# Reordering the startup and per-block loads on the sync queue, splitting the row loads in two, and rearranging the per-tile work of ScalarE and VectorE in the projection phase

A Trainium2 kernel in raw Bass, reviewed for correctness before it was run.

## The reference

~~~python
import numpy as np
import jax
import jax.numpy as jnp
def _softmax(x, axis=-1):
    return jax.nn.softmax(x, axis=axis)
def _gelu(x):
    return jax.nn.gelu(x, approximate=True)
def _silu(x):
    return jax.nn.silu(x)
def _sigmoid(x):
    return jax.nn.sigmoid(x)
def _layernorm(x, axis=-1, eps=1e-05):
    m = jnp.mean(x, axis=axis, keepdims=True)
    v = jnp.var(x, axis=axis, keepdims=True)
    return (x - m) / jnp.sqrt(v + eps)
def _scatter_add(tgt, idx, src, axis=0):
    return tgt.at[idx].add(src)
def _segment_sum(src, seg, n):
    return jax.ops.segment_sum(src, seg, n)
kernel_name = 'mk_sandwich_d1_jaxref_r4_050e3d'
def setup_inputs(seed: int=0):
    np.random.seed(seed)
    _w = jnp.asarray
    def _L0_attn_setup():
        import jax, jax.numpy as jnp
        import numpy as np
        H = 1024
        D = H // 4
        key = jax.random.key(seed)
        k1, k2, k3, k4, k5 = jax.random.split(key, 5)
        x = jax.random.normal(k1, (4, 1024, H), dtype=jnp.float32)
        s_in = 1.0 / np.sqrt(H)
        Wqkv = jax.random.normal(k2, (H, 3 * D), dtype=jnp.float32) * s_in
        bqkv = jax.random.normal(k3, (3 * D,), dtype=jnp.float32) * 0.01
        Wo = jax.random.normal(k4, (D, H), dtype=jnp.float32) * (1.0 / np.sqrt(D))
        bo = jax.random.normal(k5, (H,), dtype=jnp.float32) * 0.01
        return {'x': x, 'Wqkv': Wqkv, 'bqkv': bqkv, 'Wo': Wo, 'bo': bo}
    _L0_attn_in = _L0_attn_setup()
    def _L0_ffn_setup():
        import jax, jax.numpy as jnp
        import numpy as np
        D = 1024
        F = 2752
        B, S = (4, 512)
        key = jax.random.key(seed)
        k_x, k_g, k_u, k_d = jax.random.split(key, 4)
        scale = 0.02
        return {'x': jax.random.normal(k_x, (B, S, D), dtype=jnp.float32), 'W_gate': jax.random.normal(k_g, (F, D), dtype=jnp.float32) * scale, 'W_up': jax.random.normal(k_u, (F, D), dtype=jnp.float32) * scale, 'W_down': jax.random.normal(k_d, (D, F), dtype=jnp.float32) * scale}
    _L0_ffn_in = _L0_ffn_setup()
    _d = {'L0_attn_x': _L0_attn_in['x'], 'L0_attn_Wqkv': _L0_attn_in['Wqkv'], 'L0_attn_bqkv': _L0_attn_in['bqkv'], 'L0_attn_Wo': _L0_attn_in['Wo'], 'L0_attn_bo': _L0_attn_in['bo'], 'L0_ffn_W_gate': _L0_ffn_in['W_gate'], 'L0_ffn_W_up': _L0_ffn_in['W_up'], 'L0_ffn_W_down': _L0_ffn_in['W_down']}
    _x0 = _d['L0_attn_x']
    _d['L0_attn_x'] = jax.random.normal(jax.random.fold_in(jax.random.key(seed), 1), (1, 2048, 1024), dtype=_x0.dtype)
    del _x0
    return _d
def reference(L0_attn_x, L0_attn_Wqkv, L0_attn_bqkv, L0_attn_Wo, L0_attn_bo, L0_ffn_W_gate, L0_ffn_W_up, L0_ffn_W_down):
    def _L0_attn_ref(x, Wqkv, bqkv, Wo, bo):
        import jax, jax.numpy as jnp
        import numpy as np
        H = 1024
        D = H // 4
        B, S, C = x.shape
        d = C // 4
        qkv = jnp.einsum('bsc,cf->bsf', x, Wqkv) + bqkv
        qkv = qkv.reshape(B, S, 3, d)
        q, k, v = (qkv[:, :, 0], qkv[:, :, 1], qkv[:, :, 2])
        scale = 1.0 / jnp.sqrt(jnp.float32(d)).astype(x.dtype)
        attn = jnp.einsum('bqd,bkd->bqk', q, k) * scale
        attn = jax.nn.softmax(attn, axis=-1)
        out = jnp.einsum('bqk,bkd->bqd', attn, v)
        return jnp.einsum('bqd,dc->bqc', out, Wo) + bo
    def _L0_ffn_ref(x, W_gate, W_up, W_down):
        import jax, jax.numpy as jnp
        import numpy as np
        D = 1024
        F = 2752
        B, S = (4, 512)
        out_shape = x.shape[:-1] + (W_down.shape[0],)
        xt = x.reshape(-1, x.shape[-1])
        up = xt @ W_up.T
        gate = jax.nn.silu(xt @ W_gate.T)
        y = gate * up @ W_down.T
        return y.reshape(out_shape)
    x = L0_attn_x
    x = x + _layernorm(_L0_attn_ref(_layernorm(x, axis=-1), L0_attn_Wqkv, L0_attn_bqkv, L0_attn_Wo, L0_attn_bo), axis=-1)
    x = x + _layernorm(_L0_ffn_ref(_layernorm(x, axis=-1), L0_ffn_W_gate, L0_ffn_W_up, L0_ffn_W_down), axis=-1)
    return x
_drawn_inputs = setup_inputs
def setup_inputs(seed=0):
    import zlib
    import numpy as np
    out = dict(_drawn_inputs(seed))
    spreads = {}
    factors = {}
    for name, (base, spread) in spreads.items():
        noise = np.random.default_rng([zlib.crc32(name.encode()), seed]).standard_normal(out[name].shape)
        drawn = base * np.exp(spread * noise) if base else spread * noise
        out[name] = jnp.asarray(drawn.astype(out[name].dtype))
    for name, factor in factors.items():
        out[name] = (out[name] * factor).astype(out[name].dtype)
    return out
~~~

## The kernel before

This version passed the check below.

Parts that the change does not touch are left out, as marked.

~~~python
import concourse.bass as bass
from concourse import mybir
F32 = mybir.dt.float32
F32R = mybir.dt.float32r
ACT = mybir.ActivationFunctionType
ALU = mybir.AluOpType
AX = mybir.AxisListType
P = 128
S = 2048
C = 1024
D = 256
F = 2752
EPS = 1e-5
BANK = 512
KC = C // P
KD = D // P
WT = 3 * KD
TILES = S // P
BLOCK = 512
TPB = BLOCK // P
BLOCKS = S // BLOCK
FULL = F // P
REST = F - FULL * P
HALF = C // BANK
ITEM = 2048
CPI = ITEM // BANK
DOWN = (FULL - 1) // CPI
UPS = FULL + 1
ITEMS = UPS + HALF * (DOWN + 1)
POOL_K = 3
DVE_K = KC - POOL_K
HIGH, LOW = 0, 1
assert 2 * REST == P and FULL == CPI * DOWN + 1 and ITEMS % 2 == 0
def transformer_block(nc, x, xt, wqkv, bqk, bv, wo, bo, wffn, out):
    KB = 1024
# ... lines 36 to 46 left out
    norm_rows = at("norm_rows", 128, [2, BLOCK])
    x_rows = at("x_rows", 136, [TPB, C])
    v_half = at("v_half", 152, [D])
    v_sum = at("v_sum", 153, [2, D])
# ... lines 51 to 81 left out
        return t
    bqk_sb = tiny("bqk_sb", [2 * KD])
    minus_half = tiny("minus_half", [1])
    eps = tiny("eps", [1])
    bank_max = tiny("bank_max", [4])
    row_max = tiny("row_max", [1])
    neg_max = tiny("neg_max", [1])
    bank_sum = tiny("bank_sum", [4])
    row_sum = tiny("row_sum", [1])
    inv_sum = tiny("inv_sum", [1])
    ps = nc.alloc_psum_tensor("ps", [P, 8, BANK], F32)
    x1_dram = nc.dram_tensor("x1_dram", [S, C], F32)
    stats_dram = nc.dram_tensor("stats_dram", [BLOCKS, 2, BLOCK], F32)
    sem = nc.alloc_semaphore
    class Norm:
        def __init__(self, name, places):
            self.places = places
            self.stats = tiny(name + "_stats", [places, 2, 6])
            self.moments = tiny(name + "_moments", [2, places])
            self.var_eps = tiny(name + "_var_eps", [places])
            self.rstd = tiny(name + "_rstd", [places])
            self.stats_done = sem(name + "_stats_done")
            self.moments_done = sem(name + "_moments_done")
            self.eps_added = sem(name + "_eps_added")
            self.rstd_done = sem(name + "_rstd_done")
    norm_x = Norm("norm_x", TPB)
    norm_a = Norm("norm_a", 1)
    norm_t = Norm("norm_t", TPB)
    norm_y = Norm("norm_y", TPB)
    ident_cleared, ident_ready, scalars_set = sem("ident_cleared"), sem("ident_ready"), sem("scalars_set")
    bqk_loaded, bv_loaded, bo_loaded = sem("bqk_loaded"), sem("bv_loaded"), sem("bo_loaded")
    wqkv_loaded = [sem(f"wqkv_loaded{m}") for m in range(WT)]
    wqkv_high, wqk_low, wv_low = sem("wqkv_high"), sem("wqk_low"), sem("wv_low")
    wo_loaded, wo_high, wo_low = sem("wo_loaded"), sem("wo_high"), sem("wo_low")
    x_loaded = [sem(f"x_loaded{i}") for i in range(TPB)]
    xn_done, xt_ready, xt_high, xt_low = sem("xn_done"), sem("xt_ready"), sem("xt_high"), sem("xt_low")
    rows_first_loaded, rows_loaded, xt_loaded = sem("rows_first_loaded"), sem("rows_loaded"), sem("xt_loaded")
    stats_stored, norm_rows_loaded = sem("stats_stored"), sem("norm_rows_loaded")
    xt_centred, xt_normed, v_halfway = sem("xt_centred"), sem("xt_normed"), sem("v_halfway")
    xt_centred_pool, xt_normed_pool = sem("xt_centred_pool"), sem("xt_normed_pool")
    qk_ready, q_copied, k_high, k_low = sem("qk_ready"), sem("q_copied"), sem("k_high"), sem("k_low")
    v_ready, v_halved, v_summed = sem("v_ready"), sem("v_halved"), sem("v_summed")
    v_high, v_low = sem("v_high"), sem("v_low")
    q_high, q_low, s_ready = sem("q_high"), sem("q_low"), sem("s_ready")
    bank_maxed, row_maxed, max_negated = sem("bank_maxed"), sem("row_maxed"), sem("max_negated")
    exp_done, sum_done, sum_inverted = sem("exp_done"), sem("sum_done"), sem("sum_inverted")
    pt_ready, pt_high, pt_low = sem("pt_ready"), sem("pt_high"), sem("pt_low")
    pv_ready, o_halved, o_ready = sem("pv_ready"), sem("o_halved"), sem("o_ready")
    ot_ready, ot_high, ot_low = sem("ot_ready"), sem("ot_high"), sem("ot_low")
    a_ready, a_copied, a_normed = sem("a_ready"), sem("a_copied"), sem("a_normed")
    x_res_loaded, x1_ready = sem("x_res_loaded"), sem("x1_ready")
    stored = sem("stored")
    w_loaded = [sem("w_loaded0"), sem("w_loaded1")]
    w_high, w_low, item_used = sem("w_high"), sem("w_low"), sem("item_used")
    t_loaded = [sem(f"t_loaded{i}") for i in range(TPB)]
    r_loaded = sem("r_loaded")
    x1n_done, x1t_ready = sem("x1n_done"), sem("x1t_ready")
    x1t_high, x1t_low = sem("x1t_high"), sem("x1t_low")
    gate_ready, silu_done, prod_done = sem("gate_ready"), sem("silu_done"), sem("prod_done")
    h_high, h_low, rest_split = sem("h_high"), sem("h_low"), sem("rest_split")
    y_ready, y_copied, y_normed, y_added = sem("y_ready"), sem("y_copied"), sem("y_normed"), sem("y_added")
    def cols(i, width=P):
        return bass.ds(i * width, width) if type(i) is not int else slice(i * width, (i + 1) * width)
    def three(pe, dst, stat, mov, first, last):
        pe.matmul(dst, stat(HIGH), mov(HIGH), start=first, stop=False)
        pe.matmul(dst, stat(HIGH), mov(LOW), start=False, stop=False)
        return pe.matmul(dst, stat(LOW), mov(HIGH), start=False, stop=last)
    SHORT = UPS + DOWN
    half_items = (0, SHORT, SHORT + 1)
    with nc.Block() as block:
        @block.sync
        def _(sp):
            for i in range(TPB):
                sp.dma_start(x_tile[:, i, :], x[i * P:(i + 1) * P, :]).then_inc(x_loaded[i], 16)
            def load_rows(b, dst, loaded):
                rows = x[b * BLOCK:(b + 1) * BLOCK, :].rearrange("(p i) c -> p i c", i=TPB)
                sp.dma_start(dst[:], rows).then_inc(loaded, 16)
            def load_wqkv(m):
                sp.dma_start(wqkv_raw[:, m, :, :], wqkv[m]).then_inc(wqkv_loaded[m], 16)
            def store_stats(b):
                sp.wait_ge(norm_x.rstd_done, b * TPB + TPB)
                for part, stat in ((0, norm_x.moments[:, 0, :]), (1, norm_x.rstd[:, :])):
                    sp.dma_start(stats_dram[b, part, :].rearrange("(p i) -> p i", i=TPB),
                                 stat).then_inc(stats_stored, 16)
            def block_normed(b):
                sp.wait_ge(xt_normed, b * DVE_K)
                sp.wait_ge(xt_normed_pool, b * POOL_K)
            def load_norm_rows(b):
                sp.wait_ge(stats_stored, b * 32)
                sp.dma_start(norm_rows[:], stats_dram[b].partition_broadcast(P)).then_inc(norm_rows_loaded, 16)
            def load_transposed(b, h):
                k = cols(h, KC // 2)
                sp.dma_start(xt_f32[:, k, :], xt[b, :, k, :]).then_inc(xt_loaded, 16)
            load_wqkv(0)
            load_wqkv(1)
            load_rows(1, rows_first, rows_first_loaded)
            sp.dma_start(bqk_sb[:], bqk[:, :]).then_inc(bqk_loaded, 16)
            sp.dma_start(bv_sb[:], bv[:, :]).then_inc(bv_loaded, 16)
            for m in range(2, WT):
                load_wqkv(m)
            load_rows(2, x_rows, rows_loaded)
            load_transposed(1, 0)
            store_stats(1)
            load_transposed(1, 1)
            load_norm_rows(1)
            for b in range(2, BLOCKS):
                store_stats(b)
                block_normed(b - 1)
                load_norm_rows(b)
                if b < BLOCKS - 1:
                    load_rows(b + 1, x_rows, rows_loaded)
                sp.wait_ge(xt_low, b * (2 * TPB))
                for h in (0, 1):
                    load_transposed(b, h)
            block_normed(BLOCKS - 1)
            sp.dma_start(wo_raw[:], wo[:, :, :]).then_inc(wo_loaded, 16)
            sp.wait_ge(v_low, TILES)
            sp.dma_start(bo_sb[:], bo[:, :]).then_inc(bo_loaded, 16)
            def load_item(s, slot):
                if type(s) is int and s in half_items:
                    sp.dma_start(w_raw[:, slot, 0:ITEM // 2], wffn[s, :, 0:ITEM // 2]).then_inc(w_loaded[slot], 16)
                else:
                    sp.dma_start(w_raw[:, slot, :], wffn[s, :, :]).then_inc(w_loaded[slot], 16)
            def load_residual(t):
                sp.dma_start(x_res[:], x[bass.ds(t * P, P), :]).then_inc(x_res_loaded, 16)
            def store_x1(t):
                sp.wait_ge(x1_ready, t + 1)
                sp.dma_start(x1_dram[bass.ds(t * P, P), :], x1_tile[:]).then_inc(stored, 16)
            def next_residual(t):
                sp.wait_ge(stored, t * 16 + 16)
                load_residual(t + 1)
            load_residual(0)
            load_item(0, 0)
            load_item(1, 1)
            with sp.Fori(0, TILES - TPB) as t:
                store_x1(t)
                next_residual(t)
            def load_t(b, i):
                sp.dma_start(t_tile[:, i, :], x1_dram[bass.ds(b * BLOCK + i * P, P), :]).then_inc(t_loaded[i], 16)
            def load_r(b, i):
                sp.dma_start(t_tile[:, i, :], x1_dram[bass.ds(b * BLOCK + i * P, P), :]).then_inc(r_loaded, 16)
            def tick(b, s, slot):
                sp.wait_ge(w_low, b * (2 * ITEMS) + s * 2 + 2)
                load_item((s + 2) % ITEMS if type(s) is int else s + 2, slot)
            tick(0, 0, 0)
            tick(0, 1, 1)
            sp.wait_ge(q_low, TILES)
            for i in range(TPB):
                load_t(0, i)
            with sp.Fori(TILES - TPB, TILES - 1) as t:
                store_x1(t)
                next_residual(t)
            store_x1(TILES - 1)
            sp.wait_ge(stored, 16 * TILES)
            def up(b, post):
                if post is not None:
                    sp.wait_ge(x1t_ready, b * (2 * TPB) + 2 * TPB)
                    for i in range(TPB):
                        load_r(post, i)
                    tick(b, 0, 0)
                    tick(b, 1, 1)
                if post is not None:
                    with sp.Fori(0, TPB) as i:
                        tick(b, i * 2 + 2, 0)
                        tick(b, i * 2 + 3, 1)
                        sp.wait_ge(y_added, post * TPB + i + 1)
                        sp.dma_start(out[bass.ds(post * BLOCK + i * P, P), :], y_tile[:, i, :]).then_inc(stored, 16)
                with sp.Fori(0 if post is None else TPB, FULL // 2) as p:
                    tick(b, p * 2 + 2, 0)
                    tick(b, p * 2 + 3, 1)
            def down(b, more):
                if more:
                    sp.wait_ge(x1t_ready, b * (2 * TPB) + 2 * TPB)
                    for i in range(TPB):
                        load_t(b + 1, i)
                else:
                    for i in range(TPB):
                        load_r(b, i)
                for s in range(UPS, ITEMS if more else ITEMS - 2):
                    tick(b, s, s % 2)
            up(0, None)
            with sp.Fori(0, BLOCKS - 1) as b:
                down(b, True)
                up(b + 1, b)
            down(BLOCKS - 1, False)
# ... lines 267 to 275 left out
        def _(pool):
# ... lines 277 to 298 left out
            def norm_share(b):
                pool.wait_ge(xt_loaded, b * 32)
                pool.wait_ge(norm_rows_loaded, b * 16)
                for j in range(POOL_K):
                    k = DVE_K + j
                    pool.tensor_tensor(xt_f32[:, k, :], xt_f32[:, k, :], norm_rows[:, 0, :],
                                       ALU.subtract).then_inc(xt_centred_pool, 1)
                for j in range(POOL_K):
                    k = DVE_K + j
                    pool.wait_ge(xt_centred_pool, b * POOL_K + (j + 1 - POOL_K))
                    pool.tensor_tensor(xt_f32[:, k, :], xt_f32[:, k, :], norm_rows[:, 1, :],
                                       ALU.mult).then_inc(xt_normed_pool, 1)
            for n in range(2 * TPB):
                rstd(norm_x, n, n % TPB)
            for d in range(KD):
                pool.wait_ge(wqkv_high, 2 * KD + d + 1)
                pool.tensor_tensor(wv[:, :, LOW, cols(d)], wqkv_raw[:, 2 * KD + d, :, :],
                                   wv[:, :, HIGH, cols(d)].bitcast(F32), ALU.subtract).then_inc(wv_low, 1)
            with pool.Fori(1, BLOCKS - 1) as b:
                norm_share(b)
                for i in range(TPB):
                    rstd(norm_x, b * TPB + (TPB + i), i)
            norm_share(BLOCKS - 1)
            with pool.Fori(0, TILES - 3) as t:
                rstd(norm_a, t, 0)
                sum_x1(t)
            rstd(norm_t, 0, 0)
            rstd(norm_t, 1, 1)
            rstd(norm_a, TILES - 3, 0)
            sum_x1(TILES - 3)
            rstd(norm_t, 2, 2)
            rstd(norm_t, 3, 3)
            for t in (TILES - 2, TILES - 1):
                rstd(norm_a, t, 0)
                sum_x1(t)
            def outputs(b):
                with pool.Fori(0, TPB) as i:
                    rstd(norm_y, b * TPB + i, 0)
                    sum_y(b, i)
            with pool.Fori(0, BLOCKS - 1) as b:
                for i in range(TPB):
                    rstd(norm_t, b * TPB + (TPB + i), i)
                outputs(b)
            for i in range(TPB):
                rstd(norm_y, (BLOCKS - 1) * TPB + i, i)
        @block.scalar
        def _(act):
            def split_wqkv(m):
                act.wait_ge(wqkv_loaded[m], 16)
                if m < 2 * KD:
                    dst = wqk[:, HIGH, :, cols(m)]
                else:
                    dst = wv[:, :, HIGH, cols(m - 2 * KD)]
                act.copy(dst, wqkv_raw[:, m, :, :]).then_inc(wqkv_high, 1)
            def xt_group(n, i, g):
                act.wait_ge(xt_ready, n * 2 + (g + 1))
                act.copy(xn_t[:, HIGH, 4 * g:4 * g + 4, cols(i)],
                         ps[:, 6 + g, :].rearrange("p (k t) -> p k t", k=4)).then_inc(xt_high, 1)
            def xt_piece(n, i, g):
                if g == 0:
                    act.wait_ge(v_halfway, n + 1)
                else:
                    act.wait_ge(v_ready, n + 1)
                act.copy(xn_t[:, HIGH, 4 * g:4 * g + 4, cols(i)],
                         xt_f32[:, 4 * g:4 * g + 4, cols(i)]).then_inc(xt_high, 1)
            def qk_out(b):
                for m in range(2 * KD):
                    act.wait_ge(qk_ready, b * (2 * KD) + (m + 1))
                    d = m % KD
                    if m < KD:
                        act.activation(q_t[:, d, cols(b, BLOCK)], ps[:, m, :], ACT.Identity,
                                       bias=bqk_sb[:, m:m + 1]).then_inc(q_copied, 1)
                    else:
                        act.activation(k_t[:, d, HIGH, cols(b, BLOCK)], ps[:, m, :], ACT.Identity,
                                       bias=bqk_sb[:, m:m + 1]).then_inc(k_high, 1)
            def v_out(n, i):
                act.wait_ge(v_summed, n + 1)
                act.copy(v[:, n, HIGH, :], v_sum[:, i % 2, :]).then_inc(v_high, 1)
            for i in range(TPB):
                xt_group(i, i, 0)
                xt_group(i, i, 1)
                if i == 0:
                    split_wqkv(0)
            for m in range(1, WT):
                split_wqkv(m)
            act.wait_ge(bqk_loaded, 16)
            act.wait_ge(norm_x.stats_done, 2 * 2 * TPB)
            with act.Fori(0, BLOCKS - 1) as b:
                qk_out(b)
                act.wait_ge(xt_normed, b * DVE_K + DVE_K)
                act.wait_ge(xt_normed_pool, b * POOL_K + POOL_K)
                for i in range(TPB):
                    xt_piece(b * TPB + i, i, 0)
                    if i > 0:
                        v_out(b * TPB + (i - 1), i - 1)
                    xt_piece(b * TPB + i, i, 1)
                v_out(b * TPB + (TPB - 1), TPB - 1)
            act.wait_ge(wo_loaded, 16)
            act.wait_ge(xt_low, 2 * TILES)
            act.copy(wo_sb[:, HIGH, :, :], wo_raw[:]).then_inc(wo_high, 1)
            qk_out(BLOCKS - 1)
            def q_split(t):
                if type(t) is not int or t > 0:
                    act.wait_ge(s_ready, t * 4)
                else:
                    act.wait_ge(q_copied, KD * BLOCKS)
                act.copy(q_tile[:, HIGH, :, :], q_t[:, :, cols(t)]).then_inc(q_high, 1)
            def split_item_high(b, s, slot, pair=None):
                whole = not (type(s) is int and s in half_items)
                pair = s // 2 if pair is None else pair
                act.wait_ge(w_loaded[slot], b * (16 * ITEMS // 2) + pair * 16 + 16)
                n = ITEM // 2
                if whole:
                    for p in (0, 1):
                        act.copy(w_sb[:, slot, HIGH, p * n:(p + 1) * n], w_raw[:, slot, p * n:(p + 1) * n]).then_inc(w_high, 1)
                else:
                    act.copy(w_sb[:, slot, HIGH, 0:n], w_raw[:, slot, 0:n]).then_inc(w_high, 2)
            def ot_split(t):
                act.wait_ge(ot_ready, t + 1)
                act.copy(o_t[:, HIGH, :, :], ps[:, 7, 0:D].rearrange("p (k t) -> p k t", k=KD)).then_inc(ot_high, 1)
            def pt_split(t, g, bank):
                act.wait_ge(pt_ready, t * 4 + (g + 1))
                act.copy(probs_t[:, HIGH, 4 * g:4 * g + 4, :],
                         ps[:, bank, :].rearrange("p (k t) -> p k t", k=4)).then_inc(pt_high, 1)
            def exponentials(t):
                act.wait_ge(max_negated, t + 1)
                for g in range(4):
                    act.activation(probs[:, cols(g, BANK)], ps[:, g, :], ACT.Exp, bias=neg_max[:],
                                   scale=float(D) ** -0.5, accum_out=bank_sum[:, g:g + 1]).then_inc(exp_done, 1)
            def o_out(t):
                act.wait_ge(sum_inverted, t + 1)
                act.wait_ge(pv_ready, t + 1)
                act.activation(o_half[:], ps[:, 6, D:2 * D], ACT.Copy, scale=inv_sum[:]).then_inc(o_halved, 1)
            def attend(t, item=None):
                inner = type(t) is not int
                if inner or t >= 2:
                    ot_split(t - 2)
                for g in range(4):
                    pt_split(t - 1, g, 4 + g % 2)
                if inner or t < TILES - 1:
                    q_split(t + 1)
                exponentials(t)
                if item is not None:
                    split_item_high(0, item, item)
                o_out(t - 1)
            q_split(0)
            first = (BLOCKS - 1) * TPB
            v_out(first, 0)
            q_split(1)
            exponentials(0)
            for i in range(1, TPB):
                v_out(first + i, i)
            attend(1, 0)
            attend(2, 1)
            with act.Fori(3, TILES - 1) as t:
                attend(t)
            attend(TILES - 1)
            def x1t_tile(n, i):
                for g in (0, 1):
                    act.wait_ge(x1t_ready, n * 2 + (g + 1))
                    act.copy(x1n_t[:, HIGH, 4 * g:4 * g + 4, cols(i)],
                             ps[:, 2 * (i % 2) + g, :].rearrange("p (k t) -> p k t", k=4)).then_inc(x1t_high, 1)
            last = TILES - 1
            pt_split(last, 0, 0)
            pt_split(last, 1, 1)
            ot_split(last - 1)
            pt_split(last, 2, 2)
            pt_split(last, 3, 3)
            x1t_tile(0, 0)
            x1t_tile(1, 1)
# ... lines 469 to 471 left out
            def tick(b, s, slot, pair=None):
                act.wait_ge(item_used, b * ITEMS + s)
                if type(s) is int and s == ITEMS - 1:
                    split_item_high(b + 1, 0, 0)
                else:
                    split_item_high(b, s + 1, 1 - slot, pair)
            def silu(b, c, slot):
# ... lines 479 to 485 left out
            def up(b, first):
                if first:
                    ot_split(TILES - 1)
                else:
                    tick(b, 0, 0)
                tick(b, 1, 1)
# ... lines 492 to 499 left out
            def down(b, more):
# ... lines 501 to 506 left out
                        x1t_tile(b * TPB + (s - UPS - 1 + TPB), s - UPS - 1)
                    if s == SHORT + 1:
                        act.wait_ge(stored, b * (16 * TPB) + 16 * TILES)
                        for i in range(TPB):
                            y_out(i, 0, TPB + i)
                for i in range(TPB):
                    if i < TPB - 1:
                        act.wait_ge(y_ready, b * (TPB - 1) + (i + 1))
                    else:
                        act.wait_ge(item_used, b * ITEMS + ITEMS)
                    y_out(i, 1, i)
            up(0, True)
            with act.Fori(0, BLOCKS - 1) as b:
                down(b, True)
                up(b + 1, False)
            down(BLOCKS - 1, False)
        @block.vector
        def _(dve):
            def row_stats(norm, i, src):
                for h in range(HALF):
                    dve.bn_stats(norm.stats[:, i, h, :], src[:, cols(h, BANK)]).then_inc(norm.stats_done, 1)
            def stats_in(norm, n):
                dve.wait_ge(norm.stats_done, n * 2 + 2)
            def moments(norm, i):
                dve.bn_aggr(norm.moments[:, :, i], norm.stats[:, i, :, :]).then_inc(norm.moments_done, 1)
            def normed(norm, n, i, src, done):
                dve.wait_ge(norm.rstd_done, n + 1)
                dve.tensor_scalar(src, src, norm.moments[:, 0, i:i + 1], norm.rstd[:, i:i + 1],
                                  ALU.subtract, ALU.mult).then_inc(done, 1)
            def low(dst, src, high):
                return dve.tensor_tensor(dst, src, high.bitcast(F32), ALU.subtract)
            def x_stats(i):
                dve.wait_ge(x_loaded[i], 16)
                row_stats(norm_x, i, x_tile[:, i, :])
            def x_normed(n, i):
                normed(norm_x, n, i, x_tile[:, i, :], xn_done)
            def split_wqk(m):
                dve.wait_ge(wqkv_high, m + 1)
                low(wqk[:, LOW, :, cols(m)], wqkv_raw[:, m, :, :], wqk[:, HIGH, :, cols(m)]).then_inc(wqk_low, 1)
            def xt_group(n, i, g):
                dve.wait_ge(xt_high, n * 2 + (g + 1))
                k = slice(4 * g, 4 * g + 4)
                low(xn_t[:, LOW, k, cols(i)], ps[:, 6 + g, :].rearrange("p (k t) -> p k t", k=4),
                    xn_t[:, HIGH, k, cols(i)]).then_inc(xt_low, 1)
            def centre(b, k):
                dve.tensor_tensor(xt_f32[:, k, :], xt_f32[:, k, :], norm_rows[:, 0, :],
                                  ALU.subtract).then_inc(xt_centred, 1)
            def scale(b, k):
                dve.wait_ge(xt_centred, b * DVE_K + (k + 1 - DVE_K))
                dve.tensor_tensor(xt_f32[:, k, :], xt_f32[:, k, :], norm_rows[:, 1, :],
                                  ALU.mult).then_inc(xt_normed, 1)
            def xt_piece(n, i, g):
                dve.wait_ge(xt_high, n * 2 + (g + 1))
                k = slice(4 * g, 4 * g + 4)
                low(xn_t[:, LOW, k, cols(i)], xt_f32[:, k, cols(i)], xn_t[:, HIGH, k, cols(i)]).then_inc(xt_low, 1)
            def k_split(b):
                for d in range(KD):
                    dve.wait_ge(k_high, b * KD + (d + 1))
                    m = KD + d
                    dve.scalar_tensor_tensor(out=k_t[:, d, LOW, cols(b, BLOCK)], in0=ps[:, m, :],
                                             scalar=bqk_sb[:, m:m + 1],
                                             in1=k_t[:, d, HIGH, cols(b, BLOCK)].bitcast(F32),
                                             op0=ALU.add, op1=ALU.subtract).then_inc(k_low, 1)
            def v_add(n, i):
                dve.wait_ge(v_ready, n + 1)
                bank = ps[:, 4 + i % 2, :]
                dve.tensor_tensor(v_half[:], bank[:, D:2 * D], bv_sb[:], ALU.add).then_inc(v_halved, 1)
                dve.wait_ge(v_halved, n + 1)
                dve.tensor_tensor(v_sum[:, i % 2, :], bank[:, 0:D], v_half[:], ALU.add).then_inc(v_summed, 1)
            def v_split(n, i):
                dve.wait_ge(v_high, n + 1)
                low(v[:, n, LOW, :], v_sum[:, i % 2, :], v[:, n, HIGH, :]).then_inc(v_low, 1)
            def project(b, more):
                if more:
                    dve.wait_ge(rows_loaded, b * 16 + 16)
                    dve.wait_ge(norm_x.moments_done, b * TPB + 2 * TPB)
                    for i in range(TPB):
                        row_stats(norm_x, i, x_rows[:, i, :])
                    stats_in(norm_x, b * TPB + (3 * TPB - 1))
                dve.wait_ge(xt_loaded, b * 32 + 32)
                dve.wait_ge(norm_rows_loaded, b * 16 + 16)
                centre(b + 1, 0)
                if more:
                    for i in range(TPB):
                        moments(norm_x, i)
                for k in range(1, DVE_K):
                    centre(b + 1, k)
                for k in range(DVE_K):
                    scale(b + 1, k)
                k_split(b)
                for i in range(TPB):
                    xt_piece(b * TPB + (TPB + i), i, 0)
                    if i > 0:
                        v_split(b * TPB + (i - 1), i - 1)
                    if i < TPB - 1:
                        v_add(b * TPB + i, i)
                    xt_piece(b * TPB + (TPB + i), i, 1)
                v_add(b * TPB + (TPB - 1), TPB - 1)
                v_split(b * TPB + (TPB - 1), TPB - 1)
            x_stats(0)
            stats_in(norm_x, 0)
            moments(norm_x, 0)
            for i in range(1, TPB):
                x_stats(i)
                stats_in(norm_x, i)
                moments(norm_x, i)
                x_normed(i - 1, i - 1)
                if i > 1:
                    xt_group(i - 2, i - 2, 0)
                    xt_group(i - 2, i - 2, 1)
            split_wqk(0)
            x_normed(TPB - 1, TPB - 1)
            for i in (TPB - 2, TPB - 1):
                xt_group(i, i, 0)
                xt_group(i, i, 1)
            split_wqk(1)
            dve.wait_ge(rows_first_loaded, 16)
            for i in range(TPB):
                row_stats(norm_x, i, rows_first[:, i, :])
                if i == TPB // 2:
                    split_wqk(2)
                stats_in(norm_x, TPB + i)
                moments(norm_x, i)
            split_wqk(3)
            dve.wait_ge(bqk_loaded, 16)
            dve.wait_ge(bv_loaded, 16)
            with dve.Fori(0, BLOCKS - 2) as b:
                project(b, True)
            project(BLOCKS - 2, False)
            dve.wait_ge(wo_high, 1)
            low(wo_sb[:, LOW, :, :], wo_raw[:], wo_sb[:, HIGH, :, :]).then_inc(wo_low, 1)
            k_split(BLOCKS - 1)
            def q_split(t):
                dve.wait_ge(q_high, t + 1)
                low(q_tile[:, LOW, :, :], q_t[:, :, cols(t)], q_tile[:, HIGH, :, :]).then_inc(q_low, 1)
            def split_item_low(b, s, slot):
                whole = not (type(s) is int and s in half_items)
                n = ITEM // 2
                for p in ((0, 1) if whole else (0,)):
                    dve.wait_ge(w_high, b * (2 * ITEMS) + s * 2 + (p + 1))
                    part = slice(p * n, (p + 1) * n)
                    low(w_sb[:, slot, LOW, part], w_raw[:, slot, part],
                        w_sb[:, slot, HIGH, part]).then_inc(w_low, 1 if whole else 2)
            def invert_sum(t):
                dve.wait_ge(exp_done, t * 4 + 4)
                dve.reduce_sum(row_sum[:], bank_sum[:], AX.X).then_inc(sum_done, 1)
                dve.wait_ge(sum_done, t + 1)
                dve.reciprocal(inv_sum[:], row_sum[:]).then_inc(sum_inverted, 1)
            def ot_split(t):
                dve.wait_ge(ot_high, t + 1)
                low(o_t[:, LOW, :, :], ps[:, 7, 0:D].rearrange("p (k t) -> p k t", k=KD),
                    o_t[:, HIGH, :, :]).then_inc(ot_low, 1)
            def maximum(t, g):
                dve.wait_ge(s_ready, t * 4 + (g + 1))
                dve.reduce_max(bank_max[:, g:g + 1], ps[:, g, :], AX.X).then_inc(bank_maxed, 1)
                if g == 3:
                    dve.wait_ge(bank_maxed, t * 4 + 4)
                    dve.reduce_max(row_max[:], bank_max[:], AX.X).then_inc(row_maxed, 1)
                    dve.wait_ge(row_maxed, t + 1)
                    dve.tensor_scalar(neg_max[:], row_max[:], -float(D) ** -0.5, None,
                                      ALU.mult).then_inc(max_negated, 1)
            def pt_split(t, g, bank):
                dve.wait_ge(pt_high, t * 4 + (g + 1))
                k = slice(4 * g, 4 * g + 4)
                low(probs_t[:, LOW, k, :], ps[:, bank, :].rearrange("p (k t) -> p k t", k=4),
                    probs_t[:, HIGH, k, :]).then_inc(pt_low, 1)
            def a_out(t, h):
                dve.wait_ge(a_ready, t * 2 + (h + 1))
                dve.tensor_tensor(x1_tile[:, cols(h, BANK)], ps[:, 4 + h, :], bo_sb[:, cols(h, BANK)],
                                  ALU.add).then_inc(a_copied, 1)
            def a_stats(t):
# ... lines 678 to 778 left out
            def tick(b, s, slot):
                if type(s) is int and s == ITEMS - 1:
                    split_item_low(b + 1, 0, 0)
                else:
                    split_item_low(b, s + 1, 1 - slot)
            def hidden(b, c, slot):
# ... lines 785 to 807 left out
            def up(b, post):
                if post is None:
                    ot_split(last)
                else:
                    tick(b, 0, 0)
                tick(b, 1, 1)
                hidden_rest(b)
                if post is None:
# ... lines 816 to 820 left out
                    a_norm(last)
                else:
                    with dve.Fori(0, TPB) as i:
                        tick(b, i * 2 + 2, 0)
# ... lines 825 to 830 left out
                        y_norm(post, i)
                with dve.Fori(0 if post is None else TPB, FULL // 2) as p:
                    tick(b, p * 2 + 2, 0)
                    hidden(b, p * 2, 1)
# ... lines 835 to 886 left out
        def _(pe):
# ... lines 888 to 973 left out
            def attend(t):
# ... lines 975 to 986 left out
                if older:
                    pe.wait_ge(ot_low, t - 1)
                else:
                    pe.wait_ge(v_low, TILES)
                for g in range(4):
# ... lines 992 to 1027 left out
            def up(b, post):
# ... lines 1029 to 1038 left out
                def gate_up(c, slot, older):
                    if older:
                        pe.wait_ge(prod_done, b * UPS + c)
                    for part in (0, 1):
                        pe.wait_ge(w_low, b * (2 * ITEMS) + c * 2 + (part + 3))
                        for k in range(KC):
                            last = three(pe, ps[:, 2 * slot + part, :],
                                         lambda p: w_sb[:, slot, p, cols(part * KC + k)],
                                         lambda p: x1n_t[:, p, k, :], k == 0, k == KC - 1)
                        last.then_inc(item_used if part else gate_ready, 1)
                if post is not None:
                    pe.wait_ge(y_copied, post * (2 * TPB) + 2 * TPB)
# ... lines 1051 to 1103 left out
def kernel(**inputs):
# ... lines 1105 to 1119 left out
    for h in range(HALF):
        part = down[:, h * BANK:(h + 1) * BANK]
        first = short + 2 if h else UPS
        for j in range(DOWN):
            wffn[first + j] = chunks(part[j * CPI * P:(j + 1) * CPI * P]).reshape(P, -1)
# ... lines 1125 to 1139 left out
    args = [nc.dram_tensor(name, value.shape, mybir.dt.from_np(value.dtype), kind="ExternalInput").ap()
            for name, value in arrays.items()]
    args.append(nc.dram_tensor("out", (S, C), F32, kind="ExternalOutput").ap())
# ... lines 1143 to 1146 left out
~~~

## The change

The change shortens the projection phase. The transposed activations of block 1 are fetched whole before the row tiles of block 2, and each row load into `x_rows` is cut into halves so that the small statistics store does not queue behind a long transfer. ScalarE starts splitting the first four column chunks as soon as VectorE has normalised them, and waits for the Pool share only before the second group. VectorE drains the V accumulators of a tile before it makes the low parts of the next block's activations.

~~~diff
--- before.py
+++ after.py
@@ -152,11 +152,11 @@
         @block.sync
         def _(sp):
             for i in range(TPB):
                 sp.dma_start(x_tile[:, i, :], x[i * P:(i + 1) * P, :]).then_inc(x_loaded[i], 16)
-            def load_rows(b, dst, loaded):
+            def load_rows(b, dst, loaded, i0=0, i1=TPB):
                 rows = x[b * BLOCK:(b + 1) * BLOCK, :].rearrange("(p i) c -> p i c", i=TPB)
-                sp.dma_start(dst[:], rows).then_inc(loaded, 16)
+                sp.dma_start(dst[:, i0:i1, :], rows[:, i0:i1, :]).then_inc(loaded, 16)
             def load_wqkv(m):
                 sp.dma_start(wqkv_raw[:, m, :, :], wqkv[m]).then_inc(wqkv_loaded[m], 16)
             def store_stats(b):
                 sp.wait_ge(norm_x.rstd_done, b * TPB + TPB)
@@ -178,19 +178,21 @@
             sp.dma_start(bqk_sb[:], bqk[:, :]).then_inc(bqk_loaded, 16)
             sp.dma_start(bv_sb[:], bv[:, :]).then_inc(bv_loaded, 16)
             for m in range(2, WT):
                 load_wqkv(m)
-            load_rows(2, x_rows, rows_loaded)
             load_transposed(1, 0)
+            load_transposed(1, 1)
+            load_rows(2, x_rows, rows_loaded, 0, TPB // 2)
             store_stats(1)
-            load_transposed(1, 1)
+            load_rows(2, x_rows, rows_loaded, TPB // 2, TPB)
             load_norm_rows(1)
             for b in range(2, BLOCKS):
                 store_stats(b)
                 block_normed(b - 1)
                 load_norm_rows(b)
                 if b < BLOCKS - 1:
-                    load_rows(b + 1, x_rows, rows_loaded)
+                    for i in (0, TPB // 2):
+                        load_rows(b + 1, x_rows, rows_loaded, i, i + TPB // 2)
                 sp.wait_ge(xt_low, b * (2 * TPB))
                 for h in (0, 1):
                     load_transposed(b, h)
             block_normed(BLOCKS - 1)
@@ -385,13 +387,14 @@
             act.wait_ge(norm_x.stats_done, 2 * 2 * TPB)
             with act.Fori(0, BLOCKS - 1) as b:
                 qk_out(b)
                 act.wait_ge(xt_normed, b * DVE_K + DVE_K)
-                act.wait_ge(xt_normed_pool, b * POOL_K + POOL_K)
                 for i in range(TPB):
                     xt_piece(b * TPB + i, i, 0)
                     if i > 0:
                         v_out(b * TPB + (i - 1), i - 1)
+                    else:
+                        act.wait_ge(xt_normed_pool, b * POOL_K + POOL_K)
                     xt_piece(b * TPB + i, i, 1)
                 v_out(b * TPB + (TPB - 1), TPB - 1)
             act.wait_ge(wo_loaded, 16)
             act.wait_ge(xt_low, 2 * TILES)
@@ -577,9 +580,9 @@
                 dve.wait_ge(v_high, n + 1)
                 low(v[:, n, LOW, :], v_sum[:, i % 2, :], v[:, n, HIGH, :]).then_inc(v_low, 1)
             def project(b, more):
                 if more:
-                    dve.wait_ge(rows_loaded, b * 16 + 16)
+                    dve.wait_ge(rows_loaded, b * 32 + 32)
                     dve.wait_ge(norm_x.moments_done, b * TPB + 2 * TPB)
                     for i in range(TPB):
                         row_stats(norm_x, i, x_rows[:, i, :])
                     stats_in(norm_x, b * TPB + (3 * TPB - 1))
@@ -594,13 +597,13 @@
                 for k in range(DVE_K):
                     scale(b + 1, k)
                 k_split(b)
                 for i in range(TPB):
-                    xt_piece(b * TPB + (TPB + i), i, 0)
                     if i > 0:
                         v_split(b * TPB + (i - 1), i - 1)
                     if i < TPB - 1:
                         v_add(b * TPB + i, i)
+                    xt_piece(b * TPB + (TPB + i), i, 0)
                     xt_piece(b * TPB + (TPB + i), i, 1)
                 v_add(b * TPB + (TPB - 1), TPB - 1)
                 v_split(b * TPB + (TPB - 1), TPB - 1)
             x_stats(0)
~~~

## The check

The check is the build for the chip, then a run in the instruction-level simulator with its race detector on. The run must end, and the outputs must be finite and agree with the reference within bounds. The ways it can end:

A. it passes
B. a data race: two accesses to the same memory (SBUF, PSUM or DRAM) that nothing orders, a PSUM bank conflict among them
C. a semaphore race: a wait that different increments can meet, or an increment or clear that is not ordered with a wait and can change what the wait sees
D. deadlock or hang: instructions wait on each other for ever, whether the build finds the cycle, the simulator stops, or the run times out
E. NaN or inf turns up in an output or on the way
F. wrong values: finite, but they differ from the reference by more than the check allows
G. a read of memory that was never written or still holds another tile's data, or an access out of bounds
H. the build refuses the kernel: no space, an operand or instruction that the hardware rules do not allow, or a check of the builder such as low-precision accumulation
I. the chip stops the program with an error

## The review, before the run

**`rows_loaded` counts.** The semaphore has one waiter, `project(b, True)` for b = 0 and 1, which now waits for `b * 32 + 32`.
- Before the loop, `load_rows(2, ...)` is issued twice, giving 32. At b = 2 the loop issues block 3 twice, giving 64. At b = 3 nothing is issued.
- The waits are 32 and 64, each the full total of what can be in flight.
- The Trainium skill's page "DMA: Bandwidth & Descriptors" warns about two transfers sharing one semaphore when a wait can pass on partial counts. Here no third transfer can start early. Block 3 follows `store_stats(2)`, which needs `rstd_done` at 12 and therefore the statistics of block 2.
- That same chain orders the reuse of `x_rows` after `row_stats`.

**Slices.** `dst[:, i0:i1, :]` and `rows[:, i0:i1, :]` are both [128, 2, 1024] for a half. The defaults keep `rows_first` whole.

**Startup cycle.** The second half of block 2 sits behind `store_stats(1)`, which needs eight `rstd` results. Their moments come from VectorE's prologue, before `project(0)` waits for 32. There is no cycle.

**Earlier `load_transposed(1, 1)`.** This transfer used to follow a wait on `rstd_done` at 8 and now follows none.
- If the upper 8 KB of `xt_f32` shared bytes with a startup buffer, that wait was its protection. The address lines are not shown, so this place deserves the least trust.
- `load_transposed(1, 0)` was already unguarded.
- ScalarE waits for `norm_x.stats_done` at 16 before `qk_out`. This suggests that `rows_first` lies under `q_t`, `k_t` or `v`. Those are live together with `xt_f32`, so they cannot share its bytes.
- The rows now take the same "half, stats store, half" form, which points to queue timing as the reason for the old order.
- An overlap with `x_tile` or `wqkv_raw` cannot be excluded from the text.
- `xt_loaded` still reaches 32 for block 1.

**Later wait on `xt_normed_pool`.** `DVE_K` is 5 and Pool owns chunks 5 to 7.
- Group 0 reads `4 * g:4 * g + 4`, chunks 0 to 3, covered by `xt_normed`.
- Group 1 reads 4 to 7. For i = 0 the `else` branch waits immediately before it, and later tiles inherit the wait.
- VectorE's group 1 reads Pool's chunks only after `xt_high`, which ScalarE raises after that wait.
- The reload of `xt_f32` still follows `block_normed` and `xt_low`.

**New VectorE order.** Tile i now runs `v_split(i-1)`, `v_add(i)`, piece 0, piece 1.
- `v_split(i-1)` needs `v_high`. ScalarE raises it after its piece (i, 0), which needs `v_halfway`, and after `v_summed` of i-1, which VectorE raised in the previous trip.
- `v_add(i)` needs `v_ready`. PE computes that tile from the old block's `xn_t`, so no low part of the new block should be required for it. The PE code is elided, but its bank 4 or 5 can only depend on the `v_add` of i-2, which is earlier.
- ScalarE's piece (i, 1) also waits only for PE. No cycle appears. The last tile still ends with `v_add(3)`, `v_split(3)`.

**Buffers in that loop.**
- `v_half` is rewritten after `v_split(i-1)` has waited for `v_high`, which follows the previous `v_summed`.
- `v_sum[:, i % 2, :]` is rewritten after both readers of tile i-2.
- `xn_t` LOW is overwritten only after `xt_high`, hence after PE's `v_halfway` or `v_ready`. The `xt_low` increments keep their order.
- PSUM banks 4 and 5 keep the same readers and the same `v_ready` wait.

**Numerics.** No operand or rounding step changes.

Chances: A 0.88, B 0.05, C 0.01, D 0.02, E 0.01, F 0.01, G 0.01, H 0.01, I 0.00.

Forecast: A.

## The result

The version passed the check.

## An earlier try

An earlier version of this change failed with a data race:

~~~text
RaceCondition: Single-core race (core 0)
WRITE(v_half_59) without proper synchronization with prior op READ(v_half_59) which is DVE instruction #66, but this WRITE is only synchronized with DVE instructions through #65.
Prior Instruction I-1648 : DVE TensorTensor wait:S[v_halved]>=R[DVE_tmp_1643] out=[dt.float32@v_sum_60_set:[[512, 128], [1, 256]]] in=[dt.float32@ps_set+2048:[[4096, 128], [1, 256]], dt.float32@v_half_59_set:[[256, 128], [1, 256]]] op=AluOpType.add  update:S[v_summed]++1
Current Instruction I-1664 : DVE TensorTensor wait:S[v_ready]>=R[DVE_tmp_1661] out=[dt.float32@v_half_59_set:[[256, 128], [1, 256]]] in=[dt.float32@ps_set+2816:[[4096, 128], [1, 256]], dt.float32@bv_sb_61_set:[[256, 128], [1, 256]]] op=AluOpType.add  update:S[v_halved]++1
~~~

From that version to this one:

~~~diff
--- before.py
+++ after.py
@@ -592,23 +592,23 @@
                 if more:
                     for i in range(TPB):
                         moments(norm_x, i)
                 for k in range(1, DVE_K):
                     centre(b + 1, k)
                 for k in range(DVE_K):
                     scale(b + 1, k)
                 k_split(b)
                 for i in range(TPB):
+                    if i > 0:
+                        v_split(b * TPB + (i - 1), i - 1)
                     if i < TPB - 1:
                         v_add(b * TPB + i, i)
                     xt_piece(b * TPB + (TPB + i), i, 0)
-                    if i > 0:
-                        v_split(b * TPB + (i - 1), i - 1)
                     xt_piece(b * TPB + (TPB + i), i, 1)
                 v_add(b * TPB + (TPB - 1), TPB - 1)
                 v_split(b * TPB + (TPB - 1), TPB - 1)
             x_stats(0)
             stats_in(norm_x, 0)
             moments(norm_x, 0)
             for i in range(1, TPB):
                 x_stats(i)
                 stats_in(norm_x, i)
~~~

## Which parts matter

Each of these was run through the same check:

- the change without its part at lines 192 to 389 (from `load_rows(b + 1, x_rows, rows_loaded)`) of the kernel before: deadlocked ("DeadlockException: Deadlock detected! / simulate(): machine quiescent with 39 timeline(s) still parked — deadlock: /   core 0 I-147: parked on SemWait { wait: SyncWait { sync_type: semaphore, id: 103, ant_name: Some("norm_x_rstd_done"), wait_mode: sem_ge_imm, wait_value: Some(16), wait_reg: None }, receive_overhead_ns: 0 }")
- the change without its part at lines 581 to 581 (from `dve.wait_ge(rows_loaded, b * 16 + 16)`) of the kernel before: failed with a semaphore race ("SemaphoreRace: DVE (I-5365) waits for semaphore $143 rows_loaded >= 16, which can be met by SP (I-128) (incremented it to 16) and also by SP (I-132) (incremented it to 32): on hardware the wait may pass after either.")

## Why

**`v_half` in the projection loop.** VectorE writes this single buffer in the first add of `v_add` and reads it in the second. The next tile's first add writes it again, after waiting only for `v_ready`, which PE raises.

The order comes from the line above. `v_split(b * TPB + (i - 1), i - 1)` runs `dve.wait_ge(v_high, n + 1)`. ScalarE raises `v_high` in `v_out` after `act.wait_ge(v_summed, n + 1)`, and `v_summed` is the increment of the add that reads `v_half`. When `v_add` of tile i starts, VectorE has therefore been told that the read of tile i-1 finished.

The earlier try decides this. It ran `v_add(i)` first and `v_split(i-1)` two calls later. The detector reported a WRITE of `v_half_59` against a READ by DVE instruction #66, "only synchronized with DVE instructions through #65".

The operands date it. The reader takes `ps_set+2048`, which is bank 4. The writer takes `ps_set+2816`, which is columns 256 onward of bank 5. In the earlier order tile 2 to tile 3 had `v_split(2)` in between, so bank 4 followed by bank 5 is tile 0 followed by tile 1.

The `xt_high` waits in between did not help, because ScalarE runs `v_out(0)` after tile 0's two pieces and after piece (1, 0). Nor did `v_ready` of tile 1 carry it.

**`rows_loaded`.** Two halves per block give 32, then 64. The waits are `b * 32 + 32` for b = 0 and 1. Both sides had to change.
- With the old wait kept, the run failed with a semaphore race: `rows_loaded >= 16` could be met by SP I-128 or by I-132. `store_stats(1)` between the two halves does not wait for the first half to land.
- With the loop's load put back to one transfer, and the old place of ScalarE's Pool wait restored with it, the run deadlocked. Before the loop the count is 32. SP's b = 2 trip adds 16, making 48, then its b = 3 trip parks in `store_stats(3)` on `norm_x.rstd_done` at 16.
- Pool can raise the last four of those only after block 3's moments. VectorE produces them in `project(1, True)`, after its wait for 64. The count stays at 48, so SP waits on Pool, Pool on VectorE, and VectorE on a transfer that SP never issues. The message prints only SP's wait; VectorE's follows from the counts.

**`x_rows` reuse.** Block 3's halves follow `store_stats(2)`, which waits for `rstd_done` at 12. That needs block 2's moments, made after `row_stats` has read the buffer.

**Pool's share.** Group 0 reads chunks 0 to 3, and `xt_normed` covers chunks 0 to 4. Group 1 reads 4 to 7, and the `else` branch waits for `xt_normed_pool` before the first such read. VectorE's reads of those chunks follow through `xt_high`. Dropping the wait would leave ScalarE's read beside Pool's write; not run.

**`v_sum`.** VectorE rewrites a half two tiles later, after `dve.wait_ge(v_halved, n + 1)`. That increment comes from a VectorE instruction later than `v_split(i-2)`. ScalarE's read finished before `v_high`.

**Not settled.** The address lines and PE's code are left out. That `load_transposed(1, 1)` may start earlier is known here only from the clean pass.

## On a chip

The pass shows the ordering and the values as the simulator models them; whether the new order is faster on a chip is not shown by anything here. The waits on `rows_loaded` ask for the full 32 and 64, which agrees with what the Trainium skill's page "DMA: Bandwidth & Descriptors" says, that only the full count means all data has landed.

## The review in hindsight

The forecast was right, and two steps carry it. The review wrote that "`v_half` is rewritten after `v_split(i-1)` has waited for `v_high`, which follows the previous `v_summed`". That is the very order that the earlier try lacked and raced on. It also counted `rows_loaded` to 32 and 64 against both waits, the pair of edits that the two runs with a part left out show to depend on each other.

One line was thinner than it should be. "`v_sum[:, i % 2, :]` is rewritten after both readers of tile i-2" names no wait. For VectorE's own reader program order is not the ground; the self-wait on `v_halved` just before the second add is.

On `load_transposed(1, 1)` the review said openly that the addresses were not shown and gave it the least trust. The pass closed that point, not the argument about which buffers might overlap.

## What to carry to other kernels

When work is reordered on one engine, find for each buffer written again the wait that tells that engine its own earlier read has finished, and check that it still stands before the write. Here that wait sat inside a neighbouring helper, and moving the write above that helper made a race. When a transfer is split, multiply the increments at every place that issues it, raise every wait to the new total, and compare the two over all trips: one side alone gave a semaphore race, and one missed issue site gave a deadlock.
